# Filling of the expert-sorted row buffers in DRAM ahead of the routed-token scatter, and the waits tied to it

A Trainium2 kernel in raw Bass, reviewed for correctness before it was run.

## The reference

~~~python
import numpy as np
import jax
import jax.numpy as jnp
def _softmax(x, axis=-1):
    return jax.nn.softmax(x, axis=axis)
def _gelu(x):
    return jax.nn.gelu(x, approximate=True)
def _silu(x):
    return jax.nn.silu(x)
def _sigmoid(x):
    return jax.nn.sigmoid(x)
def _layernorm(x, axis=-1, eps=1e-05):
    m = jnp.mean(x, axis=axis, keepdims=True)
    v = jnp.var(x, axis=axis, keepdims=True)
    return (x - m) / jnp.sqrt(v + eps)
def _scatter_add(tgt, idx, src, axis=0):
    return tgt.at[idx].add(src)
def _segment_sum(src, seg, n):
    return jax.ops.segment_sum(src, seg, n)
kernel_name = 'mk_xattn_ffn_d1_seqx_r4_b57ee9'
def setup_inputs(seed: int=0):
    np.random.seed(seed)
    _w = jnp.asarray
    def _rec_inputs():
        import jax
        import jax.numpy as jnp
        _rk = jax.random.key(seed)
        x = -0.0002928 + 1 * jax.random.normal(jax.random.fold_in(_rk, 1), (32, 256, 256), jnp.float32)
        _lenS = 256 - jax.random.randint(jax.random.fold_in(_rk, 7), (32,), 0, max(1, 256 // 4) + 1, jnp.int32)
        _lenS2 = 256 - jax.random.randint(jax.random.fold_in(_rk, 8), (32,), 0, max(1, 256 // 4) + 1, jnp.int32)
        _ctx_1024P = jax.random.normal(jax.random.fold_in(_rk, 11), (32, 16, 256), jnp.float32)
        _ctx_1024c = jax.random.dirichlet(jax.random.fold_in(_rk, 511), 0.3 * jnp.ones((16,), jnp.float32), (32, 256))
        _ctx_1024t = jnp.einsum('bsk,bkd->bsd', _ctx_1024c, _ctx_1024P)
        _ctx_1024t = _ctx_1024t * jax.lax.rsqrt(jnp.mean(jnp.square(_ctx_1024t)) + 1e-12) * 0.953939
        ctx_1024 = -1.39393e-06 + 0.999914 * (_ctx_1024t + 0.3 * jax.random.normal(jax.random.fold_in(_rk, 611), (32, 256, 256), jnp.float32))
        fside_Bx1xSxS2_0 = -4.48278e-06 + 1.00019 * jax.random.normal(jax.random.fold_in(_rk, 12), (32, 1, 256, 256), jnp.float32)
        return (x, ctx_1024, fside_Bx1xSxS2_0)
    x, ctx_1024, fside_Bx1xSxS2_0 = _rec_inputs()
    def _L0_xattn_setup():
        import jax, jax.numpy as jnp
        import numpy as np
        B, S, D_FF = (2, 512, 256)
        NUM_HEADS, D_KV = (16, 64)
        INNER = NUM_HEADS * D_KV
        key = jax.random.key(seed)
        ks = jax.random.split(key, 8)
        scale = 1.0 / np.sqrt(D_FF)
        return {'q': jax.random.normal(ks[0], (B, S, D_FF), jnp.float32), 'k': jax.random.normal(ks[1], (B, S, D_FF), jnp.float32), 'v': jax.random.normal(ks[2], (B, S, D_FF), jnp.float32), 'attn_mask': jax.random.normal(ks[3], (B, 1, S, S), jnp.float32), 'Wq': jax.random.normal(ks[4], (INNER, D_FF), jnp.float32) * scale, 'Wk': jax.random.normal(ks[5], (INNER, D_FF), jnp.float32) * scale, 'Wv': jax.random.normal(ks[6], (INNER, D_FF), jnp.float32) * scale, 'Wo': jax.random.normal(ks[7], (D_FF, INNER), jnp.float32) * scale, 'num_heads': NUM_HEADS}
    _L0_xattn_all = _L0_xattn_setup()
    _L0_xattn_in = {k: v for k, v in _L0_xattn_all.items() if k in ('Wq', 'Wk', 'Wv', 'Wo')}
    del _L0_xattn_all
    def _L0_ffn_setup():
        import jax, jax.numpy as jnp
        import numpy as np
        from jax import lax
        DIM = 256
        INTER = 128
        N_EXPERTS = 16
        TOPK = 4
        ROUTE_SCALE = 2.5
        VOCAB = 8000
        def _silu_and_mul(gu):
            gate, up = jnp.split(gu, 2, axis=-1)
            return jax.nn.silu(gate) * up
        key = jax.random.key(seed)
        ks = jax.random.split(key, 8)
        x = jax.random.normal(ks[0], (2, 128, DIM), dtype=jnp.float32)
        input_ids = jax.random.randint(ks[1], (2, 128), 0, VOCAB)
        s = 0.02
        gate_w = jax.random.normal(ks[2], (N_EXPERTS, DIM), dtype=jnp.float32) * s
        gate_b = jax.random.normal(ks[3], (N_EXPERTS,), dtype=jnp.float32) * s
        w13 = jax.random.normal(ks[4], (N_EXPERTS, 2 * INTER, DIM), dtype=jnp.float32) * s
        w2 = jax.random.normal(ks[5], (N_EXPERTS, DIM, INTER), dtype=jnp.float32) * s
        w13_s = jax.random.normal(ks[6], (2 * INTER, DIM), dtype=jnp.float32) * s
        w2_s = jax.random.normal(ks[7], (DIM, INTER), dtype=jnp.float32) * s
        return {'x': x, 'input_ids': input_ids, 'gate_w': gate_w, 'gate_b': gate_b, 'w13': w13, 'w2': w2, 'w13_s': w13_s, 'w2_s': w2_s}
    _L0_ffn_all = _L0_ffn_setup()
    _L0_ffn_in = {k: v for k, v in _L0_ffn_all.items() if k in ('input_ids', 'gate_w', 'gate_b', 'w13', 'w2', 'w13_s', 'w2_s')}
    del _L0_ffn_all
    return {'x': x, 'ctx_1024': ctx_1024, 'fside_Bx1xSxS2_0': fside_Bx1xSxS2_0, 'L0_xattn_Wq': _L0_xattn_in['Wq'], 'L0_xattn_Wk': _L0_xattn_in['Wk'], 'L0_xattn_Wv': _L0_xattn_in['Wv'], 'L0_xattn_Wo': _L0_xattn_in['Wo'], 'L0_ffn_input_ids': _L0_ffn_in['input_ids'], 'L0_ffn_gate_w': _L0_ffn_in['gate_w'], 'L0_ffn_gate_b': _L0_ffn_in['gate_b'], 'L0_ffn_w13': _L0_ffn_in['w13'], 'L0_ffn_w2': _L0_ffn_in['w2'], 'L0_ffn_w13_s': _L0_ffn_in['w13_s'], 'L0_ffn_w2_s': _L0_ffn_in['w2_s']}
def reference(x, ctx_1024, fside_Bx1xSxS2_0, L0_xattn_Wq, L0_xattn_Wk, L0_xattn_Wv, L0_xattn_Wo, L0_ffn_input_ids, L0_ffn_gate_w, L0_ffn_gate_b, L0_ffn_w13, L0_ffn_w2, L0_ffn_w13_s, L0_ffn_w2_s):
    import jax
    import jax.numpy as jnp
    def _L0_xattn_ref(q, k, v, attn_mask, Wq, Wk, Wv, Wo, num_heads):
        import jax, jax.numpy as jnp
        import numpy as np
        B, S, D_FF = (2, 512, 256)
        NUM_HEADS, D_KV = (16, 64)
        INNER = NUM_HEADS * D_KV
        b, s, _ = q.shape
        def proj_heads(x, W):
            y = jnp.einsum('bsd,ed->bse', x, W)
            return y.reshape(b, s, num_heads, -1).transpose(0, 2, 1, 3)
        qh = proj_heads(q, Wq)
        kh = proj_heads(k, Wk)
        vh = proj_heads(v, Wv)
        scores = jnp.einsum('bhqd,bhkd->bhqk', qh, kh) + attn_mask
        probs = jax.nn.softmax(scores, axis=-1)
        ctx = jnp.einsum('bhqk,bhkd->bhqd', probs, vh)
        ctx = ctx.transpose(0, 2, 1, 3).reshape(b, s, -1)
        return jnp.einsum('bse,de->bsd', ctx, Wo)
    def _L0_ffn_ref(x, input_ids, gate_w, gate_b, w13, w2, w13_s, w2_s):
        import jax, jax.numpy as jnp
        import numpy as np
        from jax import lax
        DIM = 256
        INTER = 128
        N_EXPERTS = 16
        TOPK = 4
        ROUTE_SCALE = 2.5
        VOCAB = 8000
        def _silu_and_mul(gu):
            gate, up = jnp.split(gu, 2, axis=-1)
            return jax.nn.silu(gate) * up
        B, S, D = x.shape
        xt = x.reshape(-1, D)
        T = xt.shape[0]
        scores = jax.nn.sigmoid(xt.astype(jnp.float32) @ gate_w.T)
        biased = scores + gate_b
        _, idx = lax.top_k(biased, TOPK)
        w = jnp.take_along_axis(scores, idx, axis=-1)
        w = w / jnp.sum(w, axis=-1, keepdims=True)
        w = w * ROUTE_SCALE
        comb = jnp.zeros((T, N_EXPERTS), jnp.float32)
        comb = comb.at[jnp.arange(T)[:, None], idx].add(w)
        comb = comb.astype(x.dtype)
        def expert_body(y, args):
            w13_e, w2_e, c_e = args
            h = _silu_and_mul(xt @ w13_e.T)
            return (y + c_e[:, None] * (h @ w2_e.T), None)
        y, _ = lax.scan(expert_body, jnp.zeros_like(xt), (w13, w2, comb.T))
        y = y + _silu_and_mul(xt @ w13_s.T) @ w2_s.T
        return y.astype(x.dtype).reshape(B, S, D)
    x = x + _L0_xattn_ref(_layernorm(x, axis=-1), ctx_1024, ctx_1024, fside_Bx1xSxS2_0, L0_xattn_Wq, L0_xattn_Wk, L0_xattn_Wv, L0_xattn_Wo, 16)
    x = x + _L0_ffn_ref(_layernorm(x, axis=-1), L0_ffn_input_ids, L0_ffn_gate_w, L0_ffn_gate_b, L0_ffn_w13, L0_ffn_w2, L0_ffn_w13_s, L0_ffn_w2_s)
    return x
_drawn_inputs = setup_inputs
def setup_inputs(seed=0):
    import zlib
    import numpy as np
    out = dict(_drawn_inputs(seed))
    spreads = {}
    factors = {'L0_ffn_gate_w': 8.0,
     'L0_ffn_gate_b': 8.0,
     'L0_ffn_w13': 8.0,
     'L0_ffn_w2': 8.0,
     'L0_ffn_w13_s': 8.0,
     'L0_ffn_w2_s': 8.0}
    for name, (base, spread) in spreads.items():
        noise = np.random.default_rng([zlib.crc32(name.encode()), seed]).standard_normal(out[name].shape)
        drawn = base * np.exp(spread * noise) if base else spread * noise
        out[name] = jnp.asarray(drawn.astype(out[name].dtype))
    for name, factor in factors.items():
        out[name] = (out[name] * factor).astype(out[name].dtype)
    return out
~~~

## The kernel before

This version passed the check below.

Parts that the change does not touch are left out, as marked.

~~~python
from contextlib import ExitStack
import concourse.bass as bass
from concourse import mybir
F32 = mybir.dt.float32
F32R = mybir.dt.float32r
U32 = mybir.dt.uint32
I32 = mybir.dt.int32
BF16 = mybir.dt.bfloat16
ALU = mybir.AluOpType
ACT = mybir.ActivationFunctionType
AXX = mybir.AxisListType.X
P = 128
EPS = 1e-5
TOPK = 4
ROUTE_SCALE = 2.5
BIG = 3.0e38
DMA = 16
N_EXPERTS = 16
BATCH_TOKENS = 256
BATCH_TILES = BATCH_TOKENS // P
GROUP_BATCHES = (10, 10, 8, 4)
EARLY_GROUPS = 2
GROUPS = len(GROUP_BATCHES)
GROUP_START = [sum(GROUP_BATCHES[:g]) for g in range(GROUPS + 1)]
EARLY = GROUP_START[EARLY_GROUPS]
PAIRS_OF = [((n * BATCH_TOKENS * TOPK + N_EXPERTS * (P - 1)) // P + 1) // 2 for n in GROUP_BATCHES]
ROUND_TO_TILE = float(P * 2 ** 23)
# ... lines 28 to 44 left out
class Shared:
    def __init__(self, ctx, nc, B, S, D, n_exp):
        def sb(name, shape, dt=F32):
            return ctx.enter_context(nc.sbuf_tensor(name, shape, dt))
        def sem(name):
            return ctx.enter_context(nc.semaphore(name))
# ... lines 51 to 64 left out
        self.s_rows_out = [sem(f"s_rows_out{i}") for i in range(4)]
        self.s_zero = [sem(f"s_zero{g}") for g in range(GROUPS)]
        self.sorted_rows = [nc.dram_tensor(f"sorted_rows{g}", [2 * PAIRS_OF[g] * P, D], F32, kind="Internal").ap()
                            for g in range(GROUPS)]
        self.xn_rows = nc.dram_tensor("xn_rows", [EARLY, S, D], F32, kind="Internal").ap()
class Router:
    def __init__(self, ctx, nc, shared, name, groups, score_buffers):
        def sb(what, shape, dt=F32):
            return ctx.enter_context(nc.sbuf_tensor(name + what, shape, dt))
        def sem(what):
            return ctx.enter_context(nc.semaphore(name + what))
# ... lines 76 to 185 left out
def attention_phase(nc, shared, ident_dram, gate_wT, gate_b, iota, x, ctxT, mask, wqT, wkT, wvT, woT, x2):
    B, S, D = x.shape
    INNER = wqT.shape[1]
    DH = 64
    H = INNER // DH
    NT = S // P
    NK = D // P
    NP = H // 2
    NE = INNER // P
    G = B * H
    EXP_LAG, T_LAG, PV_LAG, SUM_LAG = 1, 3, 4, 5
    E_RING, PT_RING, QK_RING = 5, 3, 3
    QK_LEAD = QK_RING - 1
    CM_STEP, CS_STEP = 1, 3
    BN_STEPS, AG_STEP, XN_STEPS, XT_STEP = (0, 2), 4, (6, 8), 9
    V_STEPS = (12 - H, 13 - H, 4, 5)
    WO_STEPS = (14, H, H + 6, H + 8)
    BN2_STEPS, AG2_STEP, XN2_STEP, XN_OUT_STEP, RT_STEP, LG_STEP = (10, 11), 12, 13, 14, 15, 1
    ROUTE_FROM = [(GROUP_START[g + 1] + 1) * H + LG_STEP for g in range(EARLY_GROUPS)]
    SCATTERS = [BATCH_TILES * TOPK * n for n in GROUP_BATCHES[:EARLY_GROUPS]]
# ... lines 206 to 211 left out
    CLEAR_ROWS = 1024
    clear_at = {}
    for g in range(GROUPS):
        for n in range(2 * PAIRS_OF[g] * P // CLEAR_ROWS):
            turn = len(clear_at)
            clear_at[(turn // 2) * H + (CS_STEP + 2, CS_STEP + 10)[turn % 2] if turn < 16 else (turn - 8) * H + CS_STEP + 2] = (g, n)
    assert max(clear_at) < G
    with ExitStack() as ctx:
        def sb(name, shape, dt=F32):
            return ctx.enter_context(nc.sbuf_tensor(name, shape, dt))
        def sem(name):
            return ctx.enter_context(nc.semaphore(name))
# ... lines 224 to 227 left out
        CW = NT * S
        chunks = [(w[k * P:(k + 1) * P, c:c + CW], [part[:, k, c:c + CW] for part in parts])
                  for w, parts in ((wkT, wk), (wqT, wq), (wvT, wv)) for k in range(NK) for c in range(0, INNER, CW)]
        EC = CW // D
        chunks += [(woT[c * P:(c + EC) * P, :].rearrange("(k p) n -> p k n", p=P), [part[:, c:c + EC, :] for part in wo])
                   for c in range(0, NE, EC)]
        W_K = NK * INNER // CW
        W_Q, W_V, W_O = 2 * W_K, 3 * W_K, len(chunks)
# ... lines 236 to 241 left out
        xn = shared.rows.tile(2)
        xnT = [pair_of(f"xnT{i}", [P, NK, S]) for i in range(2)]
        cT = [pair_of(f"cT{i}", [P, NK, S]) for i in range(2)]
        V = sb("V", [P, NT, NP, 4, DH], F32R)
        att = pair_of("att", [P, NE, S])
        att_sum = [sb(f"att_sum{i}", [P, S]) for i in range(2)]
        K_HI, Q_HI, K_LO, Q_LO = range(4)
# ... lines 249 to 252 left out
        E = [sb(f"E{i}", [P, NT, S]) for i in range(E_RING)]
        PT = [pair_of(f"PT{i}", [P, NT, S]) for i in range(PT_RING)]
# ... lines 255 to 279 left out
        pj = [ctx.enter_context(nc.psum_tensor(f"pj{i}", [P, 512], F32)) for i in range(2)]
        pS = [ctx.enter_context(nc.psum_tensor(f"pS{i}", [P, NT, S], F32)) for i in range(2)]
        pT = [ctx.enter_context(nc.psum_tensor(f"pT{i}", [P, NT, S], F32)) for i in range(2)]
        pV = [ctx.enter_context(nc.psum_tensor(f"pV{i}", [P, 512], F32)) for i in range(2)]
# ... lines 284 to 297 left out
        FIRST = -1
# ... lines 299 to 331 left out
            for what in first[1:1 + QK_LEAD]:
                part(what)
            for i in range(W_Q, W_V):
                weight(i)
            for what in first[1 + QK_LEAD:]:
                part(what)
        WO_LAST = 2 * NT - 1
        assert len(V_STEPS) == 2 * NT == len(WO_STEPS)
        def qk_buf(pair):
            return pair % QK_RING
        def half(a):
            return slice(a * DH, (a + 1) * DH)
        def stacked_here(eng, pair, a):
            eng.wait_ge(s_qkst[pair % 2][a], 2 * DMA * (pair // 2 + 1))
        block = ctx.enter_context(nc.Block())
        @block.sync
        def _(sp):
            def load_x(n):
                if n < B:
                    if n >= x_in.size:
                        sp.wait_ge(s_x2out[n % x_in.size], DMA * (n // x_in.size))
                        sp.wait_ge(s_xn2, NT * (min(n - x_in.size, EARLY - 1) + 1))
                    sp.dma_start(x_in.tile(n)[:, :, :], x[n].rearrange("(t p) d -> p t d", p=P)).then_inc(x_in.sem(n), DMA)
            def load_context(n):
                if n < B:
                    if n >= c_in.size:
                        sp.wait_ge(s_clo, n - c_in.size + 1)
                    sp.dma_start(c_in.tile(n)[:, :, :], ctxT[n].rearrange("(k p) s -> p k s", p=P)).then_inc(c_in.sem(n), DMA)
            def load_mask(n):
                if n < B:
                    if n >= 2:
                        sp.wait_ge(s_max, H * (n - 1))
                    sp.dma_start(m_in.tile(n)[:, :, :], mask[n, 0].rearrange("(t p) s -> p t s", p=P)).then_inc(m_in.sem(n), DMA)
            def load_weights(i):
                if i in left_by:
                    first = left_by[i]
                    if first < W_V:
                        sp.wait_ge(s_wlo, first + 1)
                    else:
                        sp.wait_ge(s_olo, first - W_V + 1)
                sp.dma_start(staged(i), chunks[i][0]).then_inc(s_stage[i], DMA)
            def stack(pair):
                src, to = qk_sp[qk_buf(pair)], qk_st[pair % 2]
                sp.wait_ge(s_pjfree, number[("q", pair)] + 1)
                if pair == 0:
                    sp.wait_ge(s_qkz, 4)
                for a in range(2):
                    if pair >= 2:
                        sp.wait_ge(s_S, 2 * (pair - 2) + a + 1)
                    sp.dma_start(f32(to[half(a), a, :, :]), f32(src[half(a), K_HI:Q_LO, :])).then_inc(s_qkst[pair % 2][a], DMA)
                    sp.dma_start(f32(to[half(1 - a), a, 0:2, :]), f32(src[half(a), K_HI:Q_LO + 1:Q_LO, :])).then_inc(
                        s_qkst[pair % 2][a], DMA)
            def store(b):
                sp.wait_ge(s_pjfree, number[("wo", b, WO_LAST)] + 1)
                sp.dma_start(x2[b].rearrange("(t p) d -> p t d", p=P), x_in.tile(b)[:, :, :]).then_inc(
                    s_x2out[b % x_in.size], DMA)
            def clear_sorted(g, n):
                if n == 0:
                    sp.wait_ge(s_qkz, 4)
                to = shared.sorted_rows[g].rearrange("(c p r) d -> c p r d", p=DH, r=CLEAR_ROWS // DH)
                zeros = f32(qk_st[0][half(1), 0, K_LO, :])
                sp.dma_start(to[n], zeros.unsqueeze(1).broadcast_to([DH, CLEAR_ROWS // DH, D])).then_inc(shared.s_zero[g], DMA)
            def store_normed(b):
                sp.wait_ge(s_xn2, NT * (b + 1))
                sp.dma_start(shared.xn_rows[b].rearrange("(t p) d -> p t d", p=P), xn2[b % 2][:, :, :]).then_inc(
                    shared.s_xnout[b % 2], DMA)
            def load_normed(b):
                sp.wait_ge(shared.s_xnout[b % 2], DMA * (b // 2 + 1))
                if b >= sv.size:
                    sp.wait_ge(shared.s_scat[b % 2], NT * TOPK * DMA * (b // 2))
                sp.dma_start(sv.tile(b)[:, :, :], shared.xn_rows[b].rearrange("(t p) d -> p t d", p=P)).then_inc(sv.sem(b), DMA)
            load_x(0)
            load_context(0)
            sp.dma_start(ident[:, :], ident_dram).then_inc(shared.s_ident, DMA)
            for i in range(W_Q):
                load_weights(i)
            load_mask(0)
            for i in range(W_Q, W_V):
                load_weights(i)
            for pair in range(QK_LEAD):
                stack(pair)
            for i in range(W_V, W_O - 1):
                load_weights(i)
            sp.wait_ge(s_wlo, W_V)
            load_x(1)
            sp.dma_start(shared.gate[:, :, :], gate_wT.rearrange("(k p) e -> p k e", p=P)).then_inc(shared.s_gate, DMA)
            sp.dma_start(shared.gate_b[:, :], gate_b.partition_broadcast(P)).then_inc(shared.s_gate, DMA)
            sp.dma_start(shared.iota[:, :], iota).then_inc(shared.s_gate, DMA)
            for g in steps:
                b, h = divmod(g, H)
                for what in uses.get(g, ()):
                    if what[0] == "q":
                        stack(what[1])
                if g == 1:
                    load_weights(W_O - 1)
                if g == W_O - W_V:
                    sp.wait_ge(s_olo, W_O - W_V)
                    load_x(2)
                if g in clear_at:
                    clear_sorted(*clear_at[g])
                if h == XN_OUT_STEP and 0 <= b - 1 < EARLY:
                    store_normed(b - 1)
                if g in reload_at:
                    load_normed(reload_at[g])
                if h == CM_STEP:
                    load_context(b + 1)
                    load_mask(b + 1)
                if h == WO_STEPS[-1] - H and b:
                    store(b - 1)
                    load_x(b + 2)
        @block.gpsimd
        def _(pool):
            pool.memset(mhalf[:, :], -0.5).then_inc(s_const, 1)
            pool.wait_ge(s_const, 1)
            for i in range(2):
                for a in range(2):
                    pool.memset(f32(qk_st[i][half(1 - a), a, K_LO, :]), 0.0).then_inc(s_qkz, 1)
            pool.wait_ge(s_qkz, 4)
            pool.memset(shared.ones[:, :], 1.0).then_inc(s_ones, 1)
            pool.wait_ge(s_ones, 1)
            pool.iota(rowcol[:, :], [[1, P]], base=0, channel_multiplier=-1,
                      allow_small_or_imprecise_dtypes=True).then_inc(s_iota, 1)
            pool.iota(shared.tile_at[:, :], [[0, 1]], base=0, channel_multiplier=P,
                      allow_small_or_imprecise_dtypes=True).then_inc(s_iota, 1)
            def split_context(b):
                if b >= 2:
                    pool.wait_ge(s_pj, max(number[("k", b * NP - NP - 1)], number[("v", b - 2, 2 * NT - 1)]) + 1)
                c_in.wait(pool, b)
                hi, lo = cT[b % 2]
                pool.tensor_copy(hi[:, :, :], c_in.tile(b)[:, :, :]).then_inc(s_chi, 1)
                pool.wait_ge(s_chi, b + 1)
                pool.tensor_tensor(lo[:, :, :], c_in.tile(b)[:, :, :], f32(hi[:, :, :]), ALU.subtract).then_inc(s_clo, 1)
            def att_lo(pair):
                pool.wait_ge(s_atthi, pair + 1)
                j = pair % NP
                pool.tensor_tensor(att[1][:, j, :], att_sum[pair % 2][:, :], f32(att[0][:, j, :]), ALU.subtract).then_inc(s_attlo, 1)
            def inverse_std(b):
                pool.wait_ge(s_veps, b + 1)
                pool.tensor_tensor(rstd[:, :], veps[:, :], mhalf[:, :], ALU.pow).then_inc(s_rstd, 1)
            def inverse_std2(b):
                pool.wait_ge(s_veps2, b + 1)
                pool.tensor_tensor(rstd2[:, :], veps2[:, :], mhalf[:, :], ALU.pow).then_inc(s_rstd2, 1)
            def apply_norm2(b):
                pool.wait_ge(s_rstd2, b + 1)
                if b >= 2:
                    pool.wait_ge(shared.s_xnout[b % 2], DMA * (b // 2))
                    pool.wait_ge(s_pj, number[("rT", b - 2)] + 1)
                for t in range(NT):
                    pool.tensor_scalar(xn2[b % 2][:, t, :], x_in.tile(b)[:, t, :], mv2[:, t, 0:1], rstd2[:, t:t + 1],
                                       ALU.subtract, ALU.mult).then_inc(s_xn2, 1)
            def scatter(g, n):
                b, at = divmod(GROUP_START[g] * BATCH_TILES * TOPK + n, BATCH_TILES * TOPK)
                t, j = divmod(at, TOPK)
                if n == 0:
                    pool.wait_ge(router.s_slot, 2 * (g + 1))
                    pool.wait_ge(shared.s_zero[g], DMA * (2 * PAIRS_OF[g] * P // CLEAR_ROWS))
                if at == 0:
                    sv.wait(pool, b)
                pool.indirect_dma_start(
                    out=shared.sorted_rows[g], out_offset=bass.IndirectOffsetOnAxis(ap=shared.slot[:, b * NT + t, j:j + 1], axis=0),
                    in_=sv.tile(b)[:, t, :], in_offset=None).then_inc(shared.s_scat[b % 2], DMA)
            inverse_std(0)
            split_context(0)
            for g in range(G):
                b, h = divmod(g, H)
                if W_V + g < W_O:
                    hi, lo = chunks[W_V + g][1]
                    pool.wait_ge(s_whi, W_V + g + 1)
                    pool.tensor_tensor(lo, staged(W_V + g), f32(hi), ALU.subtract).then_inc(s_olo, 1)
                n = g - SUM_LAG
                if n >= 0 and n % 2:
                    att_lo(n // 2)
                pool.wait_ge(s_exp, g + 1)
                pool.wait_ge(s_rinv, g + 1)
                e, r = E[g % E_RING], g % E_RING
                for t in range(NT):
                    last = pool.tensor_scalar(e[:, t, :], e[:, t, :], rinv[:, r, t:t + 1], 1.0, ALU.mult, ALU.mult)
                last.then_inc(s_norm, 1)
                if h == CS_STEP and b + 1 < B:
                    split_context(b + 1)
                if h == AG_STEP and b + 1 < B:
                    inverse_std(b + 1)
                if h == AG2_STEP and 0 <= b - 1 < EARLY:
                    inverse_std2(b - 1)
                if h == XN2_STEP and 0 <= b - 1 < EARLY:
                    apply_norm2(b - 1)
                if g in scatter_at:
                    scatter(*scatter_at[g])
            for pair in range((G - SUM_LAG) // 2, G // 2):
                att_lo(pair)
        @block.tensor
        def _(pe):
            def bank(what):
                n = number[what]
                if n >= 2:
                    pe.wait_ge(s_pjfree, n - 1)
                return pj[n % 2]
            def fill(what):
                kind, n = what[0], what[1]
                ps = bank(what)
                if kind == "xT":
                    pe.wait_ge(s_xn, NT * (n + 1))
                    for t in range(NT):
                        for k in range(NK):
                            last = pe.transpose(ps[:, k * S + t * P:k * S + (t + 1) * P],
                                                xn[:, t, k * P:(k + 1) * P], ident[:, :])
                elif kind == "rT":
                    pe.wait_ge(s_xn2, NT * (n + 1))
                    for t in range(NT):
                        for k in range(NK):
                            last = pe.transpose(ps[:, k * S + t * P:k * S + (t + 1) * P],
                                                xn2[n % 2][:, t, k * P:(k + 1) * P], ident[:, :])
                elif kind == "lg":
                    if n == 0:
                        pe.wait_ge(s_gatelo, 1)
                    pe.wait_ge(s_pjfree, number[("rT", n)] + 1)
                    for t in range(NT):
                        for k in range(NK):
                            for part in range(2):
                                last = pe.matmul(ps[:, t * 2 * N_EXPERTS:(t + 1) * 2 * N_EXPERTS],
                                                 xrT[part][:, k, t * P:(t + 1) * P], gate[:, k, :],
                                                 start=k + part == 0, stop=k == NK - 1 and part == 1)
                elif kind == "rk":
                    last = router.ranks(pe, n, ps)
                elif kind == "v":
                    pe.wait_ge(s_clo, n + 1)
                    if n == 0:
                        pe.wait_ge(s_wlo, W_V)
                    half_at, t = divmod(what[2], NT)
                    for k in range(NK):
                        last = split_products(
                            pe, ps[:, :], [c[:, k, t * P:(t + 1) * P] for c in cT[n % 2]],
                            [w[:, k, half_at * 512:(half_at + 1) * 512] for w in wv], k == 0, k == NK - 1)
                elif kind == "q":
                    b, j = divmod(n, NP)
                    if n == 0:
                        pe.wait_ge(s_wlo, W_Q)
                    pe.wait_ge(s_pjfree, number[("xT", b)] + 1)
                    for k in range(NK):
                        last = split_products(
                            pe, ps[:, 0:S], [w[:, k, j * P:(j + 1) * P] for w in wq],
                            [a[:, k, :] for a in xnT[b % 2]], k == 0, k == NK - 1)
                elif kind == "k":
                    b, j = divmod(n, NP)
                    if n == 0:
                        pe.wait_ge(s_wlo, W_K)
                    pe.wait_ge(s_clo, b + 1)
                    for k in range(NK):
                        last = split_products(
                            pe, ps[:, 0:S], [w[:, k, j * P:(j + 1) * P] for w in wk],
                            [c[:, k, :] for c in cT[b % 2]], k == 0, k == NK - 1)
                else:
                    if n == 0:
                        pe.wait_ge(s_olo, W_O - W_V)
# ... lines 586 to 720 left out
        def _(dve):
            his = [0]
            def statistics(b, t):
                if t == 0:
                    x_in.wait(dve, b)
                dve.bn_stats(st6[:, t, :], x_in.tile(b)[:, t, :]).then_inc(s_bn, 1)
# ... lines 727 to 733 left out
            def apply_norm(b, t):
# ... lines 735 to 738 left out
                dve.tensor_scalar(xn[:, t, :], x_in.tile(b)[:, t, :], mv[:, t, 0:1], rstd[:, t:t + 1],
                                  ALU.subtract, ALU.mult).then_inc(s_xn, 1)
            def statistics2(b, t):
# ... lines 742 to 744 left out
                dve.bn_stats(st62[:, t, :], x_in.tile(b)[:, t, :]).then_inc(s_bn2, 1)
# ... lines 746 to 752 left out
            def lo_part(what):
# ... lines 754 to 768 left out
                if kind == "wo":
# ... lines 770 to 773 left out
                    xt = x_in.tile(n)[:, t, :]
# ... lines 775 to 811 left out
            for g in steps:
                b, h = divmod(g, H)
                if 0 <= g < G:
# ... lines 815 to 822 left out
                    for t in range(NT):
                        last = dve.tensor_tensor_reduce(
                            out=E[r][:, t, :], in0=pS[g % 2][:, t, :], in1=m_in.tile(b)[:, t, :], scale=-1.0,
# ... lines 826 to 879 left out
def expert_phase(nc, shared, x2, comb_dram, w13T, w2T, w13_sT, w2_sT, out):
    B, S, D = x2.shape
    N_EXP = w13T.shape[0]
    INTER = w2T.shape[1]
    NX = N_EXP + 1
    NT, NK = S // P, D // P
    H1 = 2 * INTER
    LATE = B - EARLY
# ... lines 888 to 890 left out
    for g in range(GROUPS):
        for k in range(PAIRS_OF[g]):
            units.append(("sorted", g, k))
            if k in dense_after.get(g, ()):
                units.append(("dense", count_of("dense", units) - LATE))
    assert count_of("dense", units) == B
    U = len(units)
    first_c = [sum(PAIRS_OF[:g]) for g in range(GROUPS + 1)]
    at_dense = {u[1]: i for i, u in enumerate(units) if u[0] == "dense"}
    at_sorted = {first_c[u[1]] + u[2]: i for i, u in enumerate(units) if u[0] == "sorted"}
# ... lines 901 to 904 left out
    SCORES_AT = [at_dense[GROUP_START[g + 1] - 1] + 1 for g in late_groups]
    ROUTE_FROM = [SCORES_AT[0] + 1, SCORES_AT[0] + 10]
# ... lines 907 to 921 left out
    STEPS = range(-7, max(gather_at) + 6)
# ... lines 923 to 937 left out
    with ExitStack() as ctx:
        def sb(name, shape, dt=F32):
            return ctx.enter_context(nc.sbuf_tensor(name, shape, dt))
        def sem(name):
            return ctx.enter_context(nc.semaphore(name))
# ... lines 943 to 945 left out
        expert_rows = [nc.dram_tensor(f"expert_rows{g}", [2 * PAIRS_OF[g] * P, D], F32, kind="Internal").ap()
# ... lines 947 to 951 left out
        x_ln = [shared.rows.tile(n) for n in range(3)] + [sb("x_ln3", [P, NT, D])]
        NLN = len(x_ln)
# ... lines 954 to 956 left out
        NACC = 4
        acc = [sb(f"acc{n}", [P, NT, D]) for n in range(NACC)]
        s_accin, s_accout = [sem(f"e_accin{n}") for n in range(NACC)], [sem(f"e_accout{n}") for n in range(NACC)]
        NXG = 4
# ... lines 961 to 966 left out
        NYS = 3
        ys = [sb(f"eys{n}", [P, NT, D]) for n in range(NYS)]
        s_yst = [sem(f"e_yst{n}") for n in range(NYS)]
        NCB = 3
        cbuf = sb("cbuf", [P, NCB, TOPK, D])
        s_cg = [sem(f"e_cg{n}") for n in range(NCB)]
        NST = 3
# ... lines 974 to 980 left out
        pT = ctx.enter_context(nc.psum_tensor("epT", [P, NK, S], F32))
        pG = [ctx.enter_context(nc.psum_tensor(f"epG{n}", [P, NT, 512], F32)) for n in range(2)]
        pH = ctx.enter_context(nc.psum_tensor("epH", [P, 512], F32))
        pY = ctx.enter_context(nc.psum_tensor("epY", [P, NT, D], F32))
        pR = ctx.enter_context(nc.psum_tensor("epR", [P, 512], F32))
# ... lines 986 to 1037 left out
            def load_acc(use):
                if use >= NACC:
                    sp.wait_ge(s_accout[use % NACC], DMA * (use // NACC))
                b = use + EARLY if use < LATE else use - LATE
                if use >= LATE + EARLY:
                    summed = dense_use(b)
                    sp.wait_ge(s_accout[summed % NACC], DMA * (summed // NACC + 1))
                else:
                    sp.wait_ge(shared.s_rows_out[b % 4], DMA * (b // 4 + 1))
                sp.dma_start(acc[use % NACC][:, :, :], rows_of(x2[b])).then_inc(s_accin[use % NACC], DMA)
            def store_sum(b):
                use = dense_use(b)
                sp.wait_ge(s_yde, turn_of[b] + 1)
                sp.dma_start(rows_of(x2[b]), acc[use % NACC][:, :, :]).then_inc(s_accout[use % NACC], DMA)
            def store_out(b):
                use = sum_use(b)
                sp.wait_ge(s_cadd, NT * (b + 1))
                sp.dma_start(rows_of(out[b]), acc[use % NACC][:, :, :]).then_inc(s_accout[use % NACC], DMA)
            def load_sorted(i):
                g, k = units[i][1:]
                c = sorted_number(i)
                if k == 0:
                    if g < EARLY_GROUPS:
                        for n in range(2):
                            batches = [b for b in range(GROUP_START[g + 1]) if b % 2 == n]
                            sp.wait_ge(shared.s_scat[n], NT * TOPK * DMA * len(batches))
                        if g == 0:
                            for n in range(2):
                                batches = [b for b in range(EARLY) if b % 2 == n]
                                sp.wait_ge(shared.s_scat[n], NT * TOPK * DMA * len(batches))
                    else:
                        sp.wait_ge(s_scat[g], GROUP_BATCHES[g] * NT * TOPK * DMA)
                if c >= NXG:
                    sp.wait_ge(s_T, at_sorted[c - NXG] + 1)
                sp.dma_start(xg[c % NXG][:, :, :], rows_of(sorted_rows[g][k * S:(k + 1) * S, :])).then_inc(s_xg[c % NXG], DMA)
            def store_sorted(i):
                g, k = units[i][1:]
                c = sorted_number(i)
                sp.wait_ge(s_ysp, c + 1)
                sp.dma_start(rows_of(expert_rows[g][k * S:(k + 1) * S, :]), ys[c % NYS][:, :, :]).then_inc(s_yst[c % NYS], DMA)
            def spread_experts(g):
                if g >= EARLY_GROUPS:
                    sp.wait_ge(router.s_ended, g - EARLY_GROUPS + 1)
                sp.dma_start(expert_of[0:1, g, :], shared.ended[:, g:g + 1]).then_inc(s_et[g], DMA)
            for i in STEPS:
                if i == -7:
                    load_weights(0)
                if is_late(i + 7):
                    load_dense(turn_of[units[i + 7][1]])
                if i == -7:
                    for g in range(EARLY_GROUPS):
                        spread_experts(g)
                    load_weights(1)
                    load_weights(2)
                if is_a("dense", i + 3) and not is_late(i + 3):
                    load_dense(turn_of[units[i + 3][1]])
                if is_late(i - 1):
                    load_acc(dense_use(units[i - 1][1]))
                for e in weights_at.get(i, ()):
                    if e and e + NST - 1 < NX:
                        load_weights(e + NST - 1)
                for c, g in enumerate(late_groups):
                    if i == ROUTE_FROM[c] + 7:
                        spread_experts(g)
                if is_a("sorted", i + 4):
                    load_sorted(i + 4)
                if is_a("sorted", i - 3):
                    store_sorted(i - 3)
                if is_late(i - 3):
                    store_sum(units[i - 3][1])
                for n in gather_at.get(i - 3, ()):
                    if n % NT == NT - 1:
                        store_out(n // NT)
                if is_a("dense", i) and not is_late(i):
                    load_acc(sum_use(units[i][1]))
                for n in gather_at.get(i, ()):
                    if n % NT == 0 and n // NT >= EARLY:
                        load_acc(sum_use(n // NT))
            for use in range(LATE + B - NACC, LATE + B):
                sp.wait_ge(s_accout[use % NACC], DMA * (use // NACC + 1))
        @block.gpsimd
        def _(pool):
            pool.memset(mhalf[:, :], -0.5).then_inc(s_const, 1)
            pool.wait_ge(s_const, 1)
            def inverse_std(m):
                pool.wait_ge(s_veps, m + 1)
                if m >= 2:
                    pool.wait_ge(s_nmr, m - 1)
                    pool.wait_ge(s_xn, m - 1)
                pool.tensor_tensor(rstd[m % 2][:, :], veps[m % 2][:, :], mhalf[:, :], ALU.pow).then_inc(s_rstd, 1)
            def weight_lo(e):
                pool.wait_ge(s_whi, e + 1)
                pool.tensor_tensor(split2(e, 1), staged(e)[1], f32(split2(e, 0)), ALU.subtract).then_inc(s_w2lo, 1)
            def scatter(n):
                b, t = divmod(n, NT)
                g = sum(b >= start for start in GROUP_START[1:GROUPS])
                if n == GROUP_START[g] * NT:
                    pool.wait_ge(router.s_slot, 2 * (g - EARLY_GROUPS + 1))
                    pool.wait_ge(shared.s_zero[g], DMA * (2 * PAIRS_OF[g] * P // 1024))
                for j in range(TOPK):
                    pool.indirect_dma_start(
                        out=sorted_rows[g], out_offset=bass.IndirectOffsetOnAxis(ap=shared.slot[:, n, j:j + 1], axis=0),
                        in_=xn[b - EARLY][:, t, :], in_offset=None).then_inc(s_scat[g], DMA)
            def gather(n):
                b = n // NT
                g = sum(b >= start for start in GROUP_START[1:GROUPS])
                if n == GROUP_START[g] * NT:
                    for r in range(NYS):
                        stored = [c for c in range(first_c[g + 1]) if c % NYS == r]
                        pool.wait_ge(s_yst[r], DMA * len(stored))
                if n == 0:
                    pool.wait_ge(s_w13lo, NX)
                    pool.wait_ge(s_w2lo, NX)
                if n >= NCB:
                    pool.wait_ge(s_cadd, n - NCB + 1)
                for j in range(TOPK):
                    pool.indirect_dma_start(
                        out=cbuf[:, n % NCB, j, :], out_offset=None, in_=expert_rows[g],
                        in_offset=bass.IndirectOffsetOnAxis(ap=shared.slot[:, n, j:j + 1], axis=0)).then_inc(s_cg[n % NCB], DMA)
            for i in STEPS:
                if is_late(i + 4):
                    inverse_std(turn_of[units[i + 4][1]])
                for e in weights_at.get(i, ()):
                    weight_lo(e)
                for n in scatter_at.get(i, ()):
                    scatter(n)
                for n in gather_at.get(i, ()):
                    gather(n)
        @block.tensor
        def _(pe):
            def transposed(i):
                u = units[i]
                if is_late(i):
                    m = turn_of[u[1]]
                    pe.wait_ge(s_xn, m + 1)
                    rows = xn[m]
                elif u[0] == "dense":
                    m = turn_of[u[1]]
                    pe.wait_ge(s_xln[m % NLN], DMA * (m // NLN + 1))
                    rows = x_ln[m % NLN]
                else:
                    c = sorted_number(i)
                    pe.wait_ge(s_xg[c % NXG], DMA * (c // NXG + 1))
                    rows = xg[c % NXG]
                if i:
                    pe.wait_ge(s_xlo, i)
                for t in range(NT):
                    for k in range(NK):
                        last = pe.transpose(pT[:, k, t * P:(t + 1) * P], rows[:, t, k * P:(k + 1) * P], shared.ident[:, :])
                last.then_inc(s_T, 1)
            experts = {}
            def gate_up(i):
                u = units[i]
                pe.wait_ge(s_xlo, i + 1)
                if i >= 2:
                    pe.wait_ge(s_hid, i - 1)
                if u[0] == "dense":
                    if i == 0:
                        pe.wait_ge(s_w13lo, 1)
                    n = H1 + N_EXP if is_late(i) else H1
                    for t in range(NT):
                        for k in range(NK):
                            last = split_products(pe, pG[i % 2][:, t, 0:n], [a[:, k, t * P:(t + 1) * P] for a in xT[i % 2]],
                                                  [w[:, k, 0:n] for w in sw13], k == 0, k == NK - 1)
                else:
                    g, k2 = u[1], u[2]
                    if k2 == 0:
                        pe.wait_ge(s_et[g], DMA)
                        if g == 0:
                            pe.wait_ge(s_w13lo, NX)
                    if k2 % 2 == 0:
                        _, values = nc.values_load_multi_w_load_instructions(
                            expert_of[0:1, g, 2 * k2:2 * k2 + 4], engines=[pe.engine], min_val=0, max_val=N_EXP - 1,
                            skip_runtime_bounds_check_because="held below the number of experts")
                        for n2 in range(4):
                            experts[g, 2 * k2 + n2] = values[n2]
                    for t in range(NT):
                        e = experts[g, 2 * k2 + t]
                        for k in range(NK):
                            last = split_products(pe, pG[i % 2][:, t, 0:H1], [a[:, k, t * P:(t + 1) * P] for a in xT[i % 2]],
                                                  [w[:, bass.ds(e, 1), k, :] for w in w13], k == 0, k == NK - 1)
                last.then_inc(s_GU, 1)
            def hidden_T(i):
                pe.wait_ge(s_hid, i + 1)
                if i:
                    pe.wait_ge(s_hlo, i)
                for t in range(NT):
                    last = pe.transpose(pH[:, t * P:(t + 1) * P], hid[i % 2][:, t, :], shared.ident[:, :])
                last.then_inc(s_hT, 1)
            def down(i):
                u = units[i]
                pe.wait_ge(s_hlo, i + 1)
                done_d, done_s = count("dense", i), count("sorted", i)
                if done_d:
                    pe.wait_ge(s_yde, done_d)
                if done_s:
                    pe.wait_ge(s_ysp, done_s)
# ... lines 1235 to 1430 left out
def program(nc, ins, out):
    B, S, D = ins["x"].shape
    n_exp = ins["gate_wT"].shape[1]
    x2 = nc.dram_tensor("x_plus_attention", [B, S, D], F32, kind="Internal").ap()
    comb = nc.dram_tensor("combination_weights", [B, n_exp, S], F32, kind="Internal").ap()
# ... lines 1436 to 1440 left out
def kernel(**inputs):
# ... lines 1442 to 1459 left out
    ins = {n: nc.dram_tensor(f"in_{n}", a.shape, mybir.dt.from_np(a.dtype), kind="ExternalInput").ap()
           for n, a in arrays.items()}
    out = nc.dram_tensor("out", arrays["x"].shape, F32, kind="ExternalOutput").ap()
# ... lines 1463 to 1466 left out
~~~

## The change

The kernel scatters normalised token rows into per-group DRAM buffers sorted by expert, with each expert's segment padded to whole tiles of 128 rows. It then runs the expert FFN tile by tile and gathers each token's four results. This version drops the zero-fill of those buffers from the attention phase and the two waits on it. Padding rows are never gathered, so the aim is to save about 40 MB of DRAM writes and their queue time.

~~~diff
--- before.py
+++ after.py
@@ -426,10 +426,8 @@
                     load_weights(W_O - 1)
                 if g == W_O - W_V:
                     sp.wait_ge(s_olo, W_O - W_V)
                     load_x(2)
-                if g in clear_at:
-                    clear_sorted(*clear_at[g])
                 if h == XN_OUT_STEP and 0 <= b - 1 < EARLY:
                     store_normed(b - 1)
                 if g in reload_at:
                     load_normed(reload_at[g])
@@ -483,9 +481,8 @@
                 b, at = divmod(GROUP_START[g] * BATCH_TILES * TOPK + n, BATCH_TILES * TOPK)
                 t, j = divmod(at, TOPK)
                 if n == 0:
                     pool.wait_ge(router.s_slot, 2 * (g + 1))
-                    pool.wait_ge(shared.s_zero[g], DMA * (2 * PAIRS_OF[g] * P // CLEAR_ROWS))
                 if at == 0:
                     sv.wait(pool, b)
                 pool.indirect_dma_start(
                     out=shared.sorted_rows[g], out_offset=bass.IndirectOffsetOnAxis(ap=shared.slot[:, b * NT + t, j:j + 1], axis=0),
@@ -1132,9 +1129,8 @@
                 b, t = divmod(n, NT)
                 g = sum(b >= start for start in GROUP_START[1:GROUPS])
                 if n == GROUP_START[g] * NT:
                     pool.wait_ge(router.s_slot, 2 * (g - EARLY_GROUPS + 1))
-                    pool.wait_ge(shared.s_zero[g], DMA * (2 * PAIRS_OF[g] * P // 1024))
                 for j in range(TOPK):
                     pool.indirect_dma_start(
                         out=sorted_rows[g], out_offset=bass.IndirectOffsetOnAxis(ap=shared.slot[:, n, j:j + 1], axis=0),
                         in_=xn[b - EARLY][:, t, :], in_offset=None).then_inc(s_scat[g], DMA)
~~~

## The check

The check is the build for the chip, then a run in the instruction-level simulator with its race detector on. The run must end, and the outputs must be finite and agree with the reference within bounds. The ways it can end:

A. it passes
B. a data race: two accesses to the same memory (SBUF, PSUM or DRAM) that nothing orders, a PSUM bank conflict among them
C. a semaphore race: a wait that different increments can meet, or an increment or clear that is not ordered with a wait and can change what the wait sees
D. deadlock or hang: instructions wait on each other for ever, whether the build finds the cycle, the simulator stops, or the run times out
E. NaN or inf turns up in an output or on the way
F. wrong values: finite, but they differ from the reference by more than the check allows
G. a read of memory that was never written or still holds another tile's data, or an access out of bounds
H. the build refuses the kernel: no space, an operand or instruction that the hardware rules do not allow, or a check of the builder such as low-precision accumulation
I. the chip stops the program with an error

## The review, before the run

**Rows written against rows read (riskiest).** Two things used to write `shared.sorted_rows[g]`: `clear_sorted`, which covered every row, and the indirect scatters, which cover only routed rows. Only the scatters remain.

`PAIRS_OF` is computed from `n * 256 * 4 + 16 * 127` rows:

| Batches in group | Pairs | Tiles | Rows allocated | Rows scattered |
|---|---|---|---|---|
| 10 | 48 | 96 | 12288 | 10240 |
| 8 | 40 | 80 | 10240 | 8192 |
| 4 | 24 | 48 | 6144 | 4096 |

Each of the four groups therefore has exactly 2048 rows that nothing writes.

The reader does not skip them. `units` runs `for k in range(PAIRS_OF[g])`, and `load_sorted` fetches `sorted_rows[g][k * S:(k + 1) * S, :]` whole. No routing avoids this. With at most 127 pad rows per expert, a ten-batch group uses at most 12272 // 128 = 95 tiles, so tile 95 is never written at all. The last tiles of expert segments are normally partly unwritten too.

**Where the unwritten values go.** The buffers are `kind="Internal"` DRAM tensors, and the simulator fills unwritten memory with NaN. `load_sorted` copies NaN into `xg`, and `transposed` feeds it to `pe.transpose(pT[...], rows[...], shared.ident)`.

The Trainium skill's "TensorE: Matmul & The Clock Gate" describes a PE transpose as a matmul in transpose mode against an identity. If it is evaluated as a product, NaN * 0 is NaN, and one pad row spoils every real token in its tile. If it only moves data, NaN stays in the pad token's column.

After a pure move, the rest is row-local. `gate_up` contracts over D with tokens as output rows, the hi/lo subtraction is elementwise, and `down` gives one row per token. `gather` indexes only `shared.slot`, so pad rows in `expert_rows` are not fetched. That is the case for passing. It needs both a pure-move transpose and a simulator that tolerates NaN in instructions along the way. The removed zeros were what made every intermediate finite.

**Ordering of scatter and load.** `load_sorted` still waits on `s_scat` with full counts: NT * TOPK * DMA = 128 per batch for early groups, and `GROUP_BATCHES[g] * NT * TOPK * DMA` for late ones. With the clears gone, no other writer of these rows needs ordering. Safe.

**Removed waits as hidden ordering.** The early scatter still has `router.s_slot` for the indices and `sv.wait(pool, b)` for the source rows. The late scatter still waits on `router.s_slot`, and its change does not touch the source handling. Safe.

**Semaphore counts.** With `clear_sorted` no longer called, `s_zero` has neither increments nor waits that execute in the code shown. The clears and both waits left together, so nothing is stranded. Safe.

**The SP queue.** `clear_sorted` also waited `s_qkz >= 4`, but `stack(0)` performs that wait itself before the loop. The clears' read of `qk_st[0]` disappears, which removes a hazard. Other SP DMAs may issue earlier, but each shown keeps its own waits. Safe.

**Build.** `clear_at`, `CLEAR_ROWS` and `clear_sorted` remain as unused definitions, and `assert max(clear_at) < G` still holds. No operand, shape, dtype or allocation changes. Safe.

**Finite wrong values.** Real rows and indices are unchanged, and unwritten rows hold NaN rather than plausible numbers. A finite mismatch is unlikely.

**Least trust.** `load_sorted` into `pe.transpose`, for tiles containing pad rows. The first exposure is group 0's first partly filled tile, and its tile 95 is certain. The fault is a read of unwritten DRAM. It should surface as NaN in the transpose or later, unless the simulator names the unwritten read itself.

Chances: A 12%, B 1%, C 1%, D 1%, E 56%, F 2%, G 26%, H 1%, I 0%.

Forecast: E.

## The result

The version produced NaN or inf.

~~~text
NonfiniteError: sorted_rows0 has 27904 nan elements, 42.578125%
~~~

## Why

**The fault.** The first hunk deletes the call `clear_sorted(*clear_at[g])`, the only shown code that wrote every row of `shared.sorted_rows[g]`. The indirect scatters that remain write one row per token and chosen expert. The reader still takes whole blocks: `load_sorted` issues `sp.dma_start(xg[c % NXG][:, :, :], rows_of(sorted_rows[g][k * S:(k + 1) * S, :]))`. Rows that pad an expert's segment to a full tile are therefore read without ever having been written, and the simulator fills such memory with NaN.

**The message.** 27904 elements at 42.578125% means 65536 elements were examined. That is 256 × 256, or S × D: exactly the source of one `load_sorted` transfer. The whole tensor would be 12288 × 256 = 3145728 elements. With D = 256, 27904 elements are 109 whole rows, so one pair of tiles in group 0 held 147 written rows and 109 unwritten ones. The error names `sorted_rows0`, which is the source in DRAM, not `xg` or a PSUM tensor. This fits a check on what the load reads, before any use in `pe.transpose`.

The rows were not merely late. For group 0, `load_sorted` waits on `shared.s_scat[n]` for all scatters of all `EARLY` batches before its first load. Group 0's ten batches among them write 10 × 256 × 4 = 10240 rows of its 12288, so 2048 rows stay unwritten for good. The failing pair is not the last one. Tile 95 can never be used, because at most 12272 // 128 = 95 tiles are needed, so the last pair would show at least 128 unwritten rows.

NaN in the scattered data itself is an unlikely source. The change leaves `load_normed`, `sv.wait(pool, b)` and the `router.s_slot` wait as they were, and the version before passed with them.

**Repair.** None is shown. The smallest one supported is to put back all three deletions, which gives the version before; that version passed. A separate rerun after this failure is not run.
- The `clear_sorted` call in the SP loop removes the unwritten reads. All four groups need it, since each leaves 2048 rows unwritten.
- The wait on `shared.s_zero[g]` in each of the two `scatter` functions does not supply values. It orders the clears before the scatters. With clears but no waits: not run.
- Clearing only the padding rows and the unused tiles would also make every read defined; not run.

**Cure or silence.** The zeros make every row that is read defined, so they remove the cause of this message. Whether they also protect `out` is not settled. `gather` fetches rows only through `shared.slot`, and the later steps shown keep one token per row, so padding results are not meant to be used. The remaining paths to real tokens in the code shown are the transposes against `shared.ident` in `transposed` and `hidden_T`, if they form NaN * 0. The run stopped too early to show that.

Also unsettled: which k failed, and whether the 109 rows lie in one tile or in both.

## On a chip

What unwritten DRAM holds on a chip is not shown. By the code shown, finite leftovers whose intermediate results also stay finite would stay in padding rows that `gather` does not fetch; leftover NaN or inf bits could reach real tokens if the transpose multiplies by its identity, as the Trainium skill's "TensorE: Matmul & The Clock Gate" describes it (`out = in.T @ identity`). No chip run is shown.

## The review in hindsight

The review named the cause and chose the right letter. The deciding step was comparing the rows scattered with the rows loaded: "Each of the four groups therefore has exactly 2048 rows that nothing writes", set against `load_sorted`, which reads each block whole.

The place was less exact. It wrote "It should surface as NaN in the transpose or later, unless the simulator names the unwritten read itself." The message names `sorted_rows0` and counts one 256 × 256 block, so the exception it allowed is what happened. The run did not get as far as the question of NaN * 0 in `pe.transpose`: the DMA that loads the block is already the first instruction to take in the unwritten rows. Its "tile 95 is certain" was true but was not what fired, since 109 rows is less than one empty tile; its other candidate, a partly filled tile, fits.

## What to carry to other kernels

When a change removes a fill of a buffer that is written by scatter, count the rows the scatter writes against the rows the reader loads. A reader that takes whole tiles reads the padding, even if nobody uses the padding's results. In this run the message named the buffer that the load reads, so "the result is thrown away later" did not defend it. Before removing a fill, check for every row still read that something else writes it first.
